# Moving the constant-one row of the router's transposed activations to another engine, in a raw-semaphore ViT block (embedding, causal attention, top-2 MoE)

A Trainium2 kernel in raw Bass, reviewed for correctness before it was run.

## The reference

~~~python
import numpy as np
import jax
import jax.numpy as jnp
def _softmax(x, axis=-1):
    return jax.nn.softmax(x, axis=axis)
def _gelu(x):
    return jax.nn.gelu(x, approximate=True)
def _silu(x):
    return jax.nn.silu(x)
def _sigmoid(x):
    return jax.nn.sigmoid(x)
def _layernorm(x, axis=-1, eps=1e-05):
    m = jnp.mean(x, axis=axis, keepdims=True)
    v = jnp.var(x, axis=axis, keepdims=True)
    return (x - m) / jnp.sqrt(v + eps)
def _scatter_add(tgt, idx, src, axis=0):
    return tgt.at[idx].add(src)
def _segment_sum(src, seg, n):
    return jax.ops.segment_sum(src, seg, n)
kernel_name = 'mk_vit_tower_cls_d1_tok_img768_r4_fd944c'
def setup_inputs(seed: int=0):
    np.random.seed(seed)
    _w = jnp.asarray
    def _rec_inputs():
        import jax
        import jax.numpy as jnp
        _rk = jax.random.key(seed)
        x = -0.000356955 + 1 * jax.random.normal(jax.random.fold_in(_rk, 1), (16, 3, 96, 96), jnp.float32)
        cls_tok = 0.02 * jax.random.normal(jax.random.fold_in(_rk, 5), (1, 1, 192), jnp.float32)
        return (x, cls_tok)
    x, cls_tok = _rec_inputs()
    def _L0_tok_setup():
        import jax, jax.numpy as jnp
        import numpy as np
        PATCH = 16
        key = jax.random.key(seed)
        k1, k2, k3 = jax.random.split(key, 3)
        x = jax.random.normal(k1, (128, 3, 224, 224), dtype=jnp.float32)
        W = jax.random.normal(k2, (192, 3, PATCH, PATCH), dtype=jnp.float32) * 0.02
        b = jax.random.normal(k3, (192,), dtype=jnp.float32) * 0.02
        return {'x': x, 'W': W, 'b': b}
    _L0_tok_all = _L0_tok_setup()
    _L0_tok_in = {k: v for k, v in _L0_tok_all.items() if k in ('W', 'b')}
    del _L0_tok_all
    def _L0_attn_setup():
        import jax, jax.numpy as jnp
        import numpy as np
        MODEL_DIM = 192
        HEADS = 12
        HEAD_DIM = MODEL_DIM // HEADS
        SEQ = 512
        def _rope_tables(seq_len, d):
            i = np.arange(d // 2, dtype=np.float64)
            theta = 10000.0 ** (-2.0 * i / d)
            m = np.arange(1, seq_len + 1, dtype=np.float64)[:, None]
            m_theta = np.repeat(m * theta[None, :], 2, axis=-1)
            return (jnp.asarray(np.cos(m_theta), jnp.float32), jnp.asarray(np.sin(m_theta), jnp.float32))
        def _shuffle(x):
            b, t, d = x.shape
            xp = x.reshape(b, t, d // 2, 2)
            xp = jnp.stack([-xp[..., 1], xp[..., 0]], axis=-1)
            return xp.reshape(b, t, d)
        def _rope(x, cos, sin):
            t = x.shape[-2]
            return x * cos[:t][None] + _shuffle(x) * sin[:t][None]
        key = jax.random.key(seed)
        kx, kq, kk, kv, ko = jax.random.split(key, 5)
        x = jax.random.normal(kx, (4, SEQ, MODEL_DIM), jnp.float32)
        std = 0.02
        W_q = jax.random.normal(kq, (MODEL_DIM, MODEL_DIM), jnp.float32) * std
        W_k = jax.random.normal(kk, (MODEL_DIM, MODEL_DIM), jnp.float32) * std
        W_v = jax.random.normal(kv, (MODEL_DIM, MODEL_DIM), jnp.float32) * std
        W_o = jax.random.normal(ko, (MODEL_DIM, MODEL_DIM), jnp.float32) * std
        return {'x': x, 'W_q': W_q, 'W_k': W_k, 'W_v': W_v, 'W_o': W_o}
    _L0_attn_all = _L0_attn_setup()
    _L0_attn_in = {k: v for k, v in _L0_attn_all.items() if k in ('W_q', 'W_k', 'W_v', 'W_o')}
    del _L0_attn_all
    def _L0_ffn_setup():
        import jax, jax.numpy as jnp
        import numpy as np
        B, T, D = (4, 512, 192)
        E, F, K = (8, 4 * 192, 2)
        key = jax.random.key(seed)
        ks = jax.random.split(key, 5)
        s = 0.02
        return {'x': jax.random.normal(ks[0], (B, T, D), dtype=jnp.float32), 'Wg': jax.random.normal(ks[1], (D, E), dtype=jnp.float32) * s, 'bg': jnp.zeros((E,), dtype=jnp.float32), 'W1': jax.random.normal(ks[2], (E, D, F), dtype=jnp.float32) * s, 'b1': jnp.zeros((E, F), dtype=jnp.float32), 'W2': jax.random.normal(ks[3], (E, F, D), dtype=jnp.float32) * s, 'b2': jnp.zeros((E, D), dtype=jnp.float32)}
    _L0_ffn_all = _L0_ffn_setup()
    _L0_ffn_in = {k: v for k, v in _L0_ffn_all.items() if k in ('Wg', 'bg', 'W1', 'b1', 'W2', 'b2')}
    del _L0_ffn_all
    return {'x': x, 'cls_tok': cls_tok, 'L0_tok_W': _L0_tok_in['W'], 'L0_tok_b': _L0_tok_in['b'], 'L0_attn_W_q': _L0_attn_in['W_q'], 'L0_attn_W_k': _L0_attn_in['W_k'], 'L0_attn_W_v': _L0_attn_in['W_v'], 'L0_attn_W_o': _L0_attn_in['W_o'], 'L0_ffn_Wg': _L0_ffn_in['Wg'], 'L0_ffn_bg': _L0_ffn_in['bg'], 'L0_ffn_W1': _L0_ffn_in['W1'], 'L0_ffn_b1': _L0_ffn_in['b1'], 'L0_ffn_W2': _L0_ffn_in['W2'], 'L0_ffn_b2': _L0_ffn_in['b2']}
def reference(x, cls_tok, L0_tok_W, L0_tok_b, L0_attn_W_q, L0_attn_W_k, L0_attn_W_v, L0_attn_W_o, L0_ffn_Wg, L0_ffn_bg, L0_ffn_W1, L0_ffn_b1, L0_ffn_W2, L0_ffn_b2):
    import jax
    import jax.numpy as jnp
    def _L0_tok_ref(x, W, b):
        import jax, jax.numpy as jnp
        import numpy as np
        PATCH = 16
        B, C, H, Wd = x.shape
        E = W.shape[0]
        p = PATCH
        xp = x.reshape(B, C, H // p, p, Wd // p, p)
        out = jnp.einsum('bchpwq,ecpq->bhwe', xp, W) + b
        return out.reshape(B, H // p * (Wd // p), E)
    def _L0_attn_ref(x, W_q, W_k, W_v, W_o):
        import jax, jax.numpy as jnp
        import numpy as np
        MODEL_DIM = 192
        HEADS = 12
        HEAD_DIM = MODEL_DIM // HEADS
        SEQ = 512
        def _rope_tables(seq_len, d):
            i = np.arange(d // 2, dtype=np.float64)
            theta = 10000.0 ** (-2.0 * i / d)
            m = np.arange(1, seq_len + 1, dtype=np.float64)[:, None]
            m_theta = np.repeat(m * theta[None, :], 2, axis=-1)
            return (jnp.asarray(np.cos(m_theta), jnp.float32), jnp.asarray(np.sin(m_theta), jnp.float32))
        def _shuffle(x):
            b, t, d = x.shape
            xp = x.reshape(b, t, d // 2, 2)
            xp = jnp.stack([-xp[..., 1], xp[..., 0]], axis=-1)
            return xp.reshape(b, t, d)
        def _rope(x, cos, sin):
            t = x.shape[-2]
            return x * cos[:t][None] + _shuffle(x) * sin[:t][None]
        b, t, d = x.shape
        cos, sin = _rope_tables(t, d)
        Q = _rope(x @ W_q.T, cos, sin)
        K = _rope(x @ W_k.T, cos, sin)
        V = x @ W_v.T
        Qh = Q.reshape(b, t, HEADS, HEAD_DIM)
        Kh = K.reshape(b, t, HEADS, HEAD_DIM)
        Vh = V.reshape(b, t, HEADS, HEAD_DIM)
        scores = jnp.einsum('bthd,bshd->bhts', Qh, Kh) / jnp.sqrt(jnp.float32(HEAD_DIM))
        mask = jnp.triu(jnp.ones((t, t), bool), k=1)
        scores = jnp.where(mask[None, None], -jnp.inf, scores)
        attn = jax.nn.softmax(scores, axis=-1)
        out = jnp.einsum('bhts,bshd->bthd', attn, Vh).reshape(b, t, d)
        return out @ W_o.T
    def _L0_ffn_ref(x, Wg, bg, W1, b1, W2, b2):
        import jax, jax.numpy as jnp
        import numpy as np
        B, T, D = (4, 512, 192)
        E, F, K = (8, 4 * 192, 2)
        b, t, d = x.shape
        x_flat = x.reshape(-1, d)
        n = x_flat.shape[0]
        gates = jax.nn.softmax(x_flat @ Wg + bg, axis=-1)
        topk_g, topk_i = jax.lax.top_k(gates, K)
        combine = jnp.zeros((n, W1.shape[0]), dtype=gates.dtype)
        combine = combine.at[jnp.arange(n)[:, None], topk_i].add(topk_g)
        h = jnp.einsum('nd,edf->enf', x_flat, W1) + b1[:, None, :]
        h = jax.nn.gelu(h, approximate=False)
        y = jnp.einsum('enf,efd->end', h, W2) + b2[:, None, :]
        out = jnp.einsum('ne,end->nd', combine, y)
        return out.reshape(b, t, d)
    h = _L0_tok_ref(x, L0_tok_W, L0_tok_b)
    h = jnp.concatenate([jnp.broadcast_to(cls_tok, (h.shape[0], 1, h.shape[2])), h], axis=1)
    h = h + _L0_attn_ref(_layernorm(h, axis=-1), L0_attn_W_q, L0_attn_W_k, L0_attn_W_v, L0_attn_W_o)
    h = h + _L0_ffn_ref(_layernorm(h, axis=-1), L0_ffn_Wg, L0_ffn_bg, L0_ffn_W1, L0_ffn_b1, L0_ffn_W2, L0_ffn_b2)
    return h
_drawn_inputs = setup_inputs
def setup_inputs(seed=0):
    import zlib
    import numpy as np
    out = dict(_drawn_inputs(seed))
    spreads = {'L0_ffn_bg': (0.0, 0.292), 'L0_ffn_b1': (0.0, 0.584), 'L0_ffn_b2': (0.0, 0.1)}
    factors = {'L0_attn_W_q': 8.0, 'L0_attn_W_k': 8.0}
    for name, (base, spread) in spreads.items():
        noise = np.random.default_rng([zlib.crc32(name.encode()), seed]).standard_normal(out[name].shape)
        drawn = base * np.exp(spread * noise) if base else spread * noise
        out[name] = jnp.asarray(drawn.astype(out[name].dtype))
    for name, factor in factors.items():
        out[name] = (out[name] * factor).astype(out[name].dtype)
    return out
~~~

## The kernel before

This version failed with a data race:

~~~text
RaceCondition: Serialization hazard (Pool instruction with Q7 core 0 writing SBUF partitions 64-79 then Pool instruction with Q7 core 4 writing SBUF partitions 64-79): the earlier instruction is Pool instruction #6 and engine Pool is only synchronized with Pool instructions through #5 when the current instruction issues; two Q7 cores both reading, or both writing, the same 16 SBUF partitions at the same time can corrupt data and hang the Pool engine (seen on trn2 hardware). Make the Pool engine wait for the earlier instruction's completion before it issues the current one.
Earlier instruction:
I-96 :  PL Memset wait:S[ones_ready]>=1 out=[dt.float32@hn2tb_set+37888:[[592, 1], [1, 592]]] mode=Const constant=1065353216  update:S[ones_ready]++1
Current instruction:
I-98 :  PL TensorTensor wait:S[rope_ready]>=1 out=[dt.float32@qk_set:[[2304, 111], [1, 384]]] in=[dt.float32@ropec_set:[[768, 111], [1, 384]], dt.float32@ropes_set:[[768, 111], [1, 384]]] op=AluOpType.add  update:S[qk_ready]++1
~~~

~~~python
import concourse.bass as bass
from concourse import mybir
from contextlib import ExitStack
F32 = mybir.dt.float32
BF16 = mybir.dt.bfloat16
FP16 = mybir.dt.float16
U32 = mybir.dt.uint32
ALU = mybir.AluOpType
ACT = mybir.ActivationFunctionType
AX = mybir.AxisListType
IMAGES = 16
SEQ = 37
GROUP = 3
TOK = GROUP * SEQ
N = IMAGES * SEQ
TILES = -(-N // TOK)
ROWS = [min(TOK, N - t * TOK) for t in range(TILES)]
D = 192
DA, DB = 128, D - 128
HEADS, HD = 12, 16
HG = 4
GROUPS = HEADS // HG
KC = 6
E = 8
F = 768
FC = F // 128
HALF = N // 2
EPS = 1e-5
def vit_block(nc, patches, w_tok, tok_rows, tok_sel, w_qkv_a, w_qkv_b, rope_cos, rope_sin, mask,
              ident, ident_half, head_mask, w_o_a, w_o_b, w_g_a, w_g_b, iota8, w1_a, w1_b, b1, w2, b2, out):
    ctx = ExitStack()
    with ctx:
        def sb(name, shape, dt=F32):
            return ctx.enter_context(nc.sbuf_tensor(name, shape, dt))
        def sem(name):
            return ctx.enter_context(nc.semaphore(name))
        bank = [ctx.enter_context(nc.psum_tensor(f"bank{i}", [128, 512], F32)) for i in range(8)]
        wtok_sb = sb("wtok_sb", [128, KC, D])
        tokrows_sb = sb("tokrows_sb", [2, D])
        toksel_sb = sb("toksel_sb", [2, N])
        wqkva_sb = sb("wqkva_sb", [DA, 3 * D])
        wqkvb_sb = sb("wqkvb_sb", [DB, 3 * D])
        cos_sb = sb("cos_sb", [TOK, D])
        sin_sb = sb("sin_sb", [TOK, D])
        mask_sb = sb("mask_sb", [TOK, TOK], BF16)
        ident_sb = sb("ident_sb", [128, 128])
        identh_sb = sb("identh_sb", [128, 128], BF16)
        headmask_sb = sb("headmask_sb", [128, 8])
        woa_sb = sb("woa_sb", [DA, D])
        wob_sb = sb("wob_sb", [DB, D])
        wga_sb = sb("wga_sb", [DA, E])
        wgb_sb = sb("wgb_sb", [DB + 1, E])
        iota_sb = sb("iota_sb", [128, E])
        w1a_sb = sb("w1a_sb", [DA, E, F])
        w1b_sb = sb("w1b_sb", [DB, E, F])
        b1_sb = sb("b1_sb", [128, E * FC])
        w2_sb = sb("w2_sb", [128, E, FC, D])
        b2_sb = sb("b2_sb", [E, D])
        h = sb("h", [TOK, TILES, D])
        stats = sb("stats", [TOK, TILES, 6])
        mv = sb("mv", [TOK, TILES, 2])
        veps = sb("veps", [TOK, TILES])
        lnv = sb("lnv", [TOK, TILES])
        r0 = sb("r0", [TOK, TILES])
        r1 = sb("r1", [TOK, TILES])
        r2 = sb("r2", [TOK, TILES])
        rstd = sb("rstd", [TOK, TILES])
        hn = sb("hn", [TOK, TILES, D])
        hnta = sb("hnta", [DA, 2, TOK])
        hntb = sb("hntb", [DB, 2, TOK])
        ropec = sb("ropec", [TOK, 2, 2 * D])
        ropes = sb("ropes", [TOK, 2, 2 * D])
        qk = sb("qk", [TOK, TILES, 2 * D])
        vp = sb("vp", [TOK, TILES, 3, HEADS, HD + 1], BF16)
        vr = sb("vr", [TOK, 2, D])
        qta = sb("qta", [DA, 2, TOK])
        qtb = sb("qtb", [DB, 2, TOK])
        kbda = sb("kbda", [DA, 2, 8, TOK])
        kbdb = sb("kbdb", [DB, 2, 4, TOK])
        smax = sb("smax", [TOK, 2, HEADS])
        pth = sb("pth", [TOK, 2, HEADS, TOK], FP16)
        ptl = sb("ptl", [TOK, 2, HEADS, TOK], FP16)
        rsum = sb("rsum", [TOK, 2, HEADS])
        ao = sb("ao", [TOK, 2, D])
        aota = sb("aota", [DA, 2, TOK])
        aotb = sb("aotb", [DB, 2, TOK])
        hn2ta = sb("hn2ta", [DA, N])
        hn2tb = sb("hn2tb", [DB + 1, N])
        gmax = sb("gmax", [TOK, TILES, 8])
        gidx = sb("gidx", [TOK, TILES, 8], U32)
        gidxf = sb("gidxf", [TOK, TILES, 8])
        gneg = sb("gneg", [TOK, TILES])
        gexp = sb("gexp", [TOK, TILES, 8])
        gsum = sb("gsum", [TOK, TILES])
        grec = sb("grec", [TOK, TILES])
        gate = sb("gate", [TOK, TILES, 2])
        comb2 = sb("comb2", [TOK, TILES, 2, E])
        comb = sb("comb", [TOK, TILES, E])
        combt = sb("combt", [E, 2, TOK])
        with nc.sbuf_tensor("x_sb", [128, TILES, KC, TOK], F32) as x_sb, \
                nc.sbuf_tensor("sd", [TOK, 2, HEADS, TOK], F32) as sd, \
                nc.sbuf_tensor("probs", [TOK, 2, HEADS, TOK], F32) as pe_:
            pass
        ht = sb("ht", [128, 2, FC, N])
        ld_x = [sem(f"ld_x{t}") for t in range(TILES)]
        ld_embed = sem("ld_embed")
        ld_attn = sem("ld_attn")
        ld_const = sem("ld_const")
        ld_moe = sem("ld_moe")
        embed_done = sem("embed_done")
        h_copied = sem("h_copied")
        veps_ready = sem("veps_ready")
        r0_ready = sem("r0_ready")
        hn_ready = sem("hn_ready")
        hnt_done = sem("hnt_done")
        hnt_copied = sem("hnt_copied")
        qk_done = sem("qk_done")
        v_done = sem("v_done")
        rope_ready = sem("rope_ready")
        qk_ready = sem("qk_ready")
        v1_ready = sem("v1_ready")
        vr_ready = sem("vr_ready")
        v2_ready = sem("v2_ready")
        v3_ready = sem("v3_ready")
        ones_ready = sem("ones_ready")
        qkt_done = sem("qkt_done")
        qt_copied = sem("qt_copied")
        kbd_ready = sem("kbd_ready")
        s_done = sem("s_done")
        sd_ready = sem("sd_ready")
        p_ready = sem("p_ready")
        pt_done = sem("pt_done")
        pth_ready = sem("pth_ready")
        ptl_ready = sem("ptl_ready")
        pv_done = sem("pv_done")
        ao_ready = sem("ao_ready")
        aot_done = sem("aot_done")
        aot_copied = sem("aot_copied")
        wo_done = sem("wo_done")
        h2_ready = sem("h2_ready")
        lg_done = sem("lg_done")
        gneg_ready = sem("gneg_ready")
        gexp_ready = sem("gexp_ready")
        comb_ready = sem("comb_ready")
        combt_done = sem("combt_done")
        combt_copied = sem("combt_copied")
        bias_done = sem("bias_done")
        l1_done = sem("l1_done")
        gelu_done = sem("gelu_done")
        l2_done = sem("l2_done")
        y_added = sem("y_added")
        dve_step = sem("dve_step")
        act_step = sem("act_step")
        stored = sem("stored")
        block = ctx.enter_context(nc.Block())
        @block.sync
        def _(sp):
            sp.dma_start(x_sb[:, 0], patches[0]).then_inc(ld_x[0], 16)
            sp.dma_start(wtok_sb[:, :, :], w_tok).then_inc(ld_embed, 16)
            sp.dma_start(tokrows_sb[:, :], tok_rows).then_inc(ld_embed, 16)
            sp.dma_start(toksel_sb[:, :], tok_sel).then_inc(ld_embed, 16)
            for t in range(1, TILES):
                sp.dma_start(x_sb[:, t], patches[t]).then_inc(ld_x[t], 16)
            sp.dma_start(ident_sb[:, :], ident).then_inc(ld_const, 16)
            sp.dma_start(identh_sb[:, :], ident_half).then_inc(ld_const, 16)
            for dst, src in ((wqkva_sb, w_qkv_a), (wqkvb_sb, w_qkv_b), (cos_sb, rope_cos), (sin_sb, rope_sin),
                             (mask_sb, mask), (headmask_sb, head_mask), (woa_sb, w_o_a), (wob_sb, w_o_b),
                             (wga_sb, w_g_a), (wgb_sb, w_g_b), (iota_sb, iota8)):
                sp.dma_start(dst[:, :], src).then_inc(ld_attn, 16)
            sp.dma_start(w1a_sb[:, :, :], w1_a).then_inc(ld_moe, 16)
            sp.dma_start(w1b_sb[:, :, :], w1_b).then_inc(ld_moe, 16)
            sp.dma_start(b1_sb[:, :], b1).then_inc(ld_moe, 16)
            sp.dma_start(w2_sb[:, :, :, :], w2).then_inc(ld_moe, 16)
            sp.dma_start(b2_sb[:, :], b2).then_inc(ld_moe, 16)
            for t in range(TILES):
                n = ROWS[t]
                sp.wait_ge(y_added, E * TILES - TILES + t + 1)
                sp.dma_start(out[t * TOK:t * TOK + n, :], h[0:n, t, :]).then_inc(stored, 16)
            sp.wait_ge(stored, 16 * TILES)
        ATTN_LOADS = 16 * 11
        @block.gpsimd
        def _(pool):
            nc.gpsimd.memset(vp[:, :, 0, :, HD:HD + 1], 1.0).then_inc(ones_ready, 1)
            pool.wait_ge(ones_ready, 1)
            nc.gpsimd.memset(hn2tb[DB:DB + 1, :], 1.0).then_inc(ones_ready, 1)
            for t in range(TILES):
                n = ROWS[t]
                pool.wait_ge(rope_ready, t + 1)
                nc.gpsimd.tensor_tensor(qk[0:n, t, :], ropec[0:n, t % 2, :], ropes[0:n, t % 2, :], ALU.add)\
                    .then_inc(qk_ready, 1)
                pool.wait_ge(v2_ready, t + 1)
                nc.gpsimd.tensor_tensor(vp[0:n, t, 2, :, 0:HD],
                                        vr[0:n, t % 2, :].rearrange("p (h d) -> p h d", d=HD),
                                        vp[0:n, t, 1, :, 0:HD], ALU.subtract).then_inc(v3_ready, 1)
        @block.tensor
        def _(pe):
            mm = nc.tensor.matmul
            tr = nc.tensor.transpose
            pe.wait_ge(ld_embed, 48)
            for t in range(TILES):
                n = ROWS[t]
                pe.wait_ge(ld_x[t], 16)
                for k in range(KC):
                    mm(bank[t][0:n, 0:D], x_sb[:, t, k, 0:n], wtok_sb[:, k, :], start=(k == 0), stop=False)
                mm(bank[t][0:n, 0:D], toksel_sb[:, t * TOK:t * TOK + n], tokrows_sb[:, :], start=False, stop=True)\
                    .then_inc(embed_done, 1)
            def turn(src, bk, n, t):
                tr(bk[0:DA, 0:n], src[0:n, t, 0:DA], ident_sb[0:n, 0:n])
                return tr(bk[0:DB, 128:128 + n], src[0:n, t, DA:D], ident_sb[0:n, 0:n])
            def normal_t(t):
                pe.wait_ge(hn_ready, t + 1)
                pe.wait_ge(h_copied, min(TILES, 5 + t))
                if t >= 2:
                    pe.wait_ge(hnt_copied, t - 1)
                turn(hn, bank[4 + t % 2], ROWS[t], t).then_inc(hnt_done, 1)
            def project(t):
                n, b = ROWS[t], t % 2
                pe.wait_ge(hnt_copied, t + 1)
                if t >= 2:
                    pe.wait_ge(rope_ready, t - 1)
                for j, (a, w) in enumerate(((hnta, wqkva_sb), (hntb, wqkvb_sb))):
                    last = mm(bank[6 + b][0:n, 0:2 * D], a[:, b, 0:n], w[:, 0:2 * D], start=(j == 0), stop=(j == 1))
                last.then_inc(qk_done, 1)
                if t >= 2:
                    pe.wait_ge(vr_ready, t - 1)
                    pe.wait_ge(v1_ready, t - 1)
                for j, (a, w) in enumerate(((hnta, wqkva_sb), (hntb, wqkvb_sb))):
                    last = mm(bank[2 + b][0:n, 0:D], a[:, b, 0:n], w[:, 2 * D:3 * D], start=(j == 0), stop=(j == 1))
                last.then_inc(v_done, 1)
            pe.wait_ge(ld_const, 32)
            pe.wait_ge(ld_attn, ATTN_LOADS)
            normal_t(0)
            for t in range(TILES):
                if t + 1 < TILES:
                    normal_t(t + 1)
                project(t)
            def qk_t(t):
                n = ROWS[t]
                pe.wait_ge(qk_ready, t + 1)
                if t == 0:
                    pe.wait_ge(rope_ready, TILES - 1)
                else:
                    pe.wait_ge(kbd_ready, t)
                    pe.wait_ge(qt_copied, t)
                for i, c in enumerate((0, D)):
                    tr(bank[6][0:DA, TOK * i:TOK * i + n], qk[0:n, t, c:c + DA], ident_sb[0:n, 0:n])
                    last = tr(bank[6][0:DB, TOK * (2 + i):TOK * (2 + i) + n], qk[0:n, t, c + DA:c + D],
                              ident_sb[0:n, 0:n])
                last.then_inc(qkt_done, 1)
            def scores(t):
                n, b = ROWS[t], t % 2
                pe.wait_ge(kbd_ready, t + 1)
                pe.wait_ge(qt_copied, t + 1)
                for g in range(GROUPS):
                    if t >= 1:
                        pe.wait_ge(sd_ready, GROUPS * (t - 1) + g + 1)
                    elif g == 2:
                        pe.wait_ge(vr_ready, TILES - 1)
                        pe.wait_ge(v1_ready, TILES - 1)
                    q, k = (qta[:, b, 0:n], kbda[:, b, HG * g:HG * g + HG, 0:n]) if g < 2 else \
                           (qtb[:, b, 0:n], kbdb[:, b, :, 0:n])
                    o = bank[g][0:n, 0:HG * TOK].rearrange("p (h s) -> p h s", s=TOK)[:, :, 0:n]
                    mm(o, q, k, start=True, stop=False)
                    mm(o, identh_sb[0:n, 0:n], mask_sb[0:n, 0:n].unsqueeze(1).to_broadcast([n, HG, n]),
                       start=False, stop=True).then_inc(s_done, 1)
            def probs_t(t):
                n, b = ROWS[t], t % 2
                for g in range(GROUPS):
                    i = GROUPS * t + g
                    pe.wait_ge(p_ready, i + 1)
                    if i >= 2:
                        pe.wait_ge(ptl_ready, i - 1)
                    elif i == 0:
                        pe.wait_ge(vr_ready, TILES)
                        pe.wait_ge(v1_ready, TILES)
                    for j in range(HG):
                        last = tr(bank[3 + i % 2][0:n, TOK * j:TOK * j + n], pe_[0:n, b, HG * g + j, 0:n],
                                  ident_sb[0:n, 0:n])
                    last.then_inc(pt_done, 1)
            def values(t):
                n, b = ROWS[t], t % 2
                pe.wait_ge(v3_ready, t + 1)
                if t == 0:
                    pe.wait_ge(ones_ready, 1)
                    pe.wait_ge(rope_ready, TILES)
                else:
                    pe.wait_ge(ao_ready, t)
                for hd in range(HEADS):
                    if hd % HG == 0:
                        pe.wait_ge(ptl_ready, GROUPS * t + hd // HG + 1)
                    c = hd * (HD + 1)
                    for i, (p, part) in enumerate(((pth, 0), (ptl, 0), (pth, 1), (ptl, 1), (pth, 2))):
                        w = HD + (part == 0)
                        last = mm(bank[7][0:n, c:c + w], p[0:n, b, hd, 0:n], vp[0:n, t, part, hd, 0:w],
                                  start=(i == 0), stop=(i == 4))
                last.then_inc(pv_done, 1)
            def attended_t(t):
                pe.wait_ge(ao_ready, t + 1)
                if t >= 1:
                    pe.wait_ge(h2_ready, t)
                b = t % 2
                n = ROWS[t]
                tr(bank[5][0:DA, 0:n], ao[0:n, b, 0:DA], ident_sb[0:n, 0:n])
                tr(bank[5][0:DB, 128:128 + n], ao[0:n, b, DA:D], ident_sb[0:n, 0:n]).then_inc(aot_done, 1)
            def out_project(t):
                n, b = ROWS[t], t % 2
                pe.wait_ge(aot_copied, t + 1)
                mm(bank[5][0:n, 256:256 + D], aota[:, b, 0:n], woa_sb[:, :], start=True, stop=False)
                mm(bank[5][0:n, 256:256 + D], aotb[:, b, 0:n], wob_sb[:, :], start=False, stop=True)\
                    .then_inc(wo_done, 1)
            qk_t(0)
            for i in range(TILES + 2):
                if i + 1 < TILES:
                    qk_t(i + 1)
                if i < TILES:
                    scores(i)
                if 2 <= i:
                    attended_t(i - 2)
                if 1 <= i <= TILES:
                    probs_t(i - 1)
                    values(i - 1)
                if 2 <= i:
                    out_project(i - 2)
            for t in range(TILES):
                n = ROWS[t]
                pe.wait_ge(hn_ready, TILES + t + 1)
                if t >= 2:
                    pe.wait_ge(hnt_copied, TILES + t - 1)
                turn(hn, bank[t % 2], n, t).then_inc(hnt_done, 1)
                pe.wait_ge(hnt_copied, TILES + t + 1)
                if t == 0:
                    pe.wait_ge(ones_ready, 2)
                if t >= 2:
                    pe.wait_ge(comb_ready, t - 1)
                o = bank[2 + t % 2][0:n, 0:E]
                mm(o, hn2ta[:, t * TOK:t * TOK + n], wga_sb[:, :], start=True, stop=False)
                mm(o, hn2tb[:, t * TOK:t * TOK + n], wgb_sb[:, :], start=False, stop=True).then_inc(lg_done, 1)
            pe.wait_ge(ld_moe, 80)
            for t in range(TILES):
                n, b = ROWS[t], t % 2
                pe.wait_ge(comb_ready, t + 1)
                if t >= 2:
                    pe.wait_ge(combt_copied, t - 1)
                tr(bank[4 + b][0:E, 0:n], comb[0:n, t, :], ident_sb[0:n, 0:n]).then_inc(combt_done, 1)
                pe.wait_ge(combt_copied, t + 1)
                if t >= 2:
                    pe.wait_ge(h2_ready, TILES + t - 1)
                mm(bank[6 + b][0:n, 0:D], combt[:, b, 0:n], b2_sb[:, :], start=True, stop=True).then_inc(bias_done, 1)
            pe.wait_ge(h2_ready, 2 * TILES)
            for e in range(E):
                for half in range(2):
                    for f in range(FC):
                        i = (e * 2 + half) * FC + f
                        if i >= 4:
                            pe.wait_ge(gelu_done, i - 3)
                        o = bank[i % 4][:, 0:HALF]
                        cols = slice(half * HALF, half * HALF + HALF)
                        mm(o, w1a_sb[:, e, f * 128:f * 128 + 128], hn2ta[:, cols], start=True, stop=False)
                        mm(o, w1b_sb[:, e, f * 128:f * 128 + 128], hn2tb[0:DB, cols], start=False, stop=True)\
                            .then_inc(l1_done, 1)
                for t in range(TILES):
                    n = ROWS[t]
                    i = e * TILES + t
                    if t == 0:
                        pe.wait_ge(gelu_done, (e + 1) * 2 * FC)
                    if i >= 4:
                        pe.wait_ge(y_added, i - 3)
                    for f in range(FC):
                        last = mm(bank[4 + i % 4][0:n, 0:D], ht[:, e % 2, f, t * TOK:t * TOK + n], w2_sb[:, e, f, :],
                                  start=(f == 0), stop=(f == FC - 1))
                    last.then_inc(l2_done, 1)
        @block.scalar
        def _(act):
            fn = nc.scalar.activation
            steps = [0]
            def step(ins):
                steps[0] += 1
                ins.then_inc(act_step, 1)
                act.wait_ge(act_step, steps[0])
            def norm_root(t, rnd):
                n = ROWS[t]
                act.wait_ge(veps_ready, rnd * TILES + t + 1)
                step(fn(lnv[0:n, t:t + 1], veps[0:n, t:t + 1], ACT.Ln))
                fn(r0[0:n, t:t + 1], lnv[0:n, t:t + 1], ACT.Exp, scale=-0.5).then_inc(r0_ready, 1)
            def copy_normal_t(t, da, dbuf, rnd, bk):
                n = ROWS[t]
                act.wait_ge(hnt_done, rnd * TILES + t + 1)
                fn(da, bk[0:DA, 0:n], ACT.Copy)
                fn(dbuf, bk[0:DB, 128:128 + n], ACT.Copy).then_inc(hnt_copied, 1)
            for t in range(TILES + 1):
                if t < TILES:
                    n = ROWS[t]
                    act.wait_ge(embed_done, t + 1)
                    fn(h[0:n, t, :], bank[t][0:n, 0:D], ACT.Copy).then_inc(h_copied, 1)
                if t >= 1:
                    norm_root(t - 1, 0)
            def first_t(t):
                if t >= 2:
                    act.wait_ge(v_done, t - 1)
                copy_normal_t(t, hnta[:, t % 2, 0:ROWS[t]], hntb[:, t % 2, 0:ROWS[t]], 0, bank[4 + t % 2])
            def v_parts(t):
                n, b = ROWS[t], t % 2
                act.wait_ge(v_done, t + 1)
                fn(vp[0:n, t, 0, :, 0:HD], bank[2 + b][0:n, 0:D].rearrange("p (h d) -> p h d", d=HD), ACT.Copy)\
                    .then_inc(v1_ready, 1)
                act.wait_ge(vr_ready, t + 1)
                fn(vp[0:n, t, 1, :, 0:HD], vr[0:n, b, :].rearrange("p (h d) -> p h d", d=HD), ACT.Copy)\
                    .then_inc(v2_ready, 1)
            first_t(0)
            for t in range(TILES):
                if t + 1 < TILES:
                    first_t(t + 1)
                v_parts(t)
            def copy_q(t):
                n, b = ROWS[t], t % 2
                act.wait_ge(qkt_done, t + 1)
                if t >= 2:
                    act.wait_ge(s_done, GROUPS * (t - 1))
                fn(qta[:, b, 0:n], bank[6][0:DA, 0:n], ACT.Copy)
                fn(qtb[:, b, 0:n], bank[6][0:DB, 2 * TOK:2 * TOK + n], ACT.Copy).then_inc(qt_copied, 1)
            def exps(t, g):
                n, b = ROWS[t], t % 2
                act.wait_ge(sd_ready, GROUPS * t + g + 1)
                if t >= 2:
                    act.wait_ge(pt_done, GROUPS * (t - 2) + g + 1)
                fn(pe_[0:n, b, HG * g:HG * g + HG, 0:n], sd[0:n, b, HG * g:HG * g + HG, 0:n], ACT.Exp,
                   scale=float(HD) ** -0.5).then_inc(p_ready, 1)
            def high(t, g):
                n, b = ROWS[t], t % 2
                i = GROUPS * t + g
                act.wait_ge(pt_done, i + 1)
                if t >= 2:
                    act.wait_ge(pv_done, t - 1)
                fn(pth[0:n, b, HG * g:HG * g + HG, 0:n],
                   bank[3 + i % 2][0:n, 0:HG * TOK].rearrange("p (h s) -> p h s", s=TOK)[:, :, 0:n], ACT.Copy)\
                    .then_inc(pth_ready, 1)
            def copy_attended(t):
                n, b = ROWS[t], t % 2
                act.wait_ge(aot_done, t + 1)
                if t >= 2:
                    act.wait_ge(wo_done, t - 1)
                fn(aota[:, b, 0:n], bank[5][0:DA, 0:n], ACT.Copy)
                fn(aotb[:, b, 0:n], bank[5][0:DB, 128:128 + n], ACT.Copy).then_inc(aot_copied, 1)
            copy_q(0)
            for i in range(TILES + 2):
                if i + 1 < TILES:
                    copy_q(i + 1)
                if i >= 2:
                    copy_attended(i - 2)
                if i < TILES:
                    exps(i, 0)
                    exps(i, 1)
                if 1 <= i <= TILES:
                    high(i - 1, 0)
                if i < TILES:
                    exps(i, 2)
                if 1 <= i <= TILES:
                    high(i - 1, 1)
                    high(i - 1, 2)
            for t in range(TILES):
                norm_root(t, 1)
            for t in range(TILES):
                n = ROWS[t]
                c = slice(t * TOK, t * TOK + n)
                copy_normal_t(t, hn2ta[:, c], hn2tb[0:DB, c], 1, bank[t % 2])
            for t in range(TILES):
                n = ROWS[t]
                act.wait_ge(gneg_ready, t + 1)
                fn(gexp[0:n, t, :], gmax[0:n, t, :], ACT.Exp, bias=gneg[0:n, t:t + 1],
                   accum_out=gsum[0:n, t:t + 1]).then_inc(gexp_ready, 1)
            for t in range(TILES):
                n, b = ROWS[t], t % 2
                act.wait_ge(combt_done, t + 1)
                if t >= 2:
                    act.wait_ge(bias_done, t - 1)
                fn(combt[:, b, 0:n], bank[4 + b][0:E, 0:n], ACT.Copy).then_inc(combt_copied, 1)
            act.wait_ge(ld_moe, 80)
            for e in range(E):
                for half in range(2):
                    for f in range(FC):
                        i = (e * 2 + half) * FC + f
                        act.wait_ge(l1_done, i + 1)
                        if e >= 2 and half == 0 and f == 0:
                            act.wait_ge(l2_done, (e - 1) * TILES)
                        fn(ht[:, e % 2, f, half * HALF:half * HALF + HALF], bank[i % 4][:, 0:HALF], ACT.Gelu,
                           bias=b1_sb[:, e * FC + f:e * FC + f + 1]).then_inc(gelu_done, 1)
        @block.vector
        def _(dve):
            v = nc.vector
            steps = [0]
            def step(ins):
                steps[0] += 1
                ins.then_inc(dve_step, 1)
                dve.wait_ge(dve_step, steps[0])
            def norm_stats(t):
                n = ROWS[t]
                step(v.bn_stats(stats[0:n, t, :], h[0:n, t, :]))
                step(v.bn_aggr(mv[0:n, t, :], stats[0:n, t, :]))
                v.tensor_scalar(veps[0:n, t:t + 1], mv[0:n, t, 1:2], EPS, None, ALU.add).then_inc(veps_ready, 1)
            def norm_apply(t, rnd):
                n = ROWS[t]
                c = slice(t, t + 1)
                dve.wait_ge(r0_ready, rnd * TILES + t + 1)
                step(v.scalar_tensor_tensor(out=r1[0:n, c], in0=r0[0:n, c], scalar=veps[0:n, c], in1=r0[0:n, c],
                                            op0=ALU.mult, op1=ALU.mult))
                step(v.tensor_scalar(r2[0:n, c], r1[0:n, c], -0.5, 1.5, ALU.mult, ALU.add))
                step(v.tensor_tensor(rstd[0:n, c], r2[0:n, c], r0[0:n, c], ALU.mult))
                v.tensor_scalar(hn[0:n, t, :], h[0:n, t, :], mv[0:n, t, 0:1], rstd[0:n, c], ALU.subtract, ALU.mult)\
                    .then_inc(hn_ready, 1)
            for t in range(TILES + 1):
                if t < TILES:
                    dve.wait_ge(h_copied, t + 1)
                    norm_stats(t)
                if t >= 1:
                    norm_apply(t - 1, 0)
            dve.wait_ge(ld_attn, ATTN_LOADS)
            for t in range(TILES):
                n, b = ROWS[t], t % 2
                dve.wait_ge(qk_done, t + 1)
                if t >= 2:
                    dve.wait_ge(qk_ready, t - 1)
                x = bank[6 + b][0:n, 0:2 * D].rearrange("p (a c) -> p a c", a=2)
                v.tensor_tensor(ropec[0:n, b, :].rearrange("p (a c) -> p a c", a=2), x,
                                cos_sb[0:n, :].unsqueeze(1).to_broadcast([n, 2, D]), ALU.mult)
                x = bank[6 + b][0:n, 0:2 * D].rearrange("p (c s) -> p c s", s=2)
                y = ropes[0:n, b, :].rearrange("p (c s) -> p c s", s=2)
                sn = sin_sb[0:n, :].rearrange("p (c s) -> p c s", s=2)
                for a in range(2):
                    for s in range(2):
                        cs = slice(a * D // 2, (a + 1) * D // 2)
                        last = v.tensor_tensor(y[:, cs, s], x[:, cs, 1 - s], sn[:, :, s], ALU.mult)
                last.then_inc(rope_ready, 1)
                dve.wait_ge(v_done, t + 1)
                dve.wait_ge(v1_ready, t + 1)
                if t >= 2:
                    dve.wait_ge(v3_ready, t - 1)
                v.tensor_tensor(vr[0:n, b, :].rearrange("p (h d) -> p h d", d=HD),
                                bank[2 + b][0:n, 0:D].rearrange("p (h d) -> p h d", d=HD),
                                vp[0:n, t, 0, :, 0:HD], ALU.subtract).then_inc(vr_ready, 1)
            def spread_k(t):
                n, b = ROWS[t], t % 2
                dve.wait_ge(qkt_done, t + 1)
                dve.wait_ge(qt_copied, t + 1)
                if t >= 2:
                    dve.wait_ge(s_done, GROUPS * (t - 1))
                v.tensor_tensor(kbda[:, b, :, 0:n], bank[6][0:DA, TOK:TOK + n].unsqueeze(1).to_broadcast([DA, 8, n]),
                                headmask_sb[0:DA, :].unsqueeze(2).to_broadcast([DA, 8, n]), ALU.mult)
                v.tensor_tensor(kbdb[:, b, :, 0:n],
                                bank[6][0:DB, 3 * TOK:3 * TOK + n].unsqueeze(1).to_broadcast([DB, 4, n]),
                                headmask_sb[0:DB, 0:4].unsqueeze(2).to_broadcast([DB, 4, n]), ALU.mult)\
                    .then_inc(kbd_ready, 1)
            def less_max(t):
                n, b = ROWS[t], t % 2
                for g in range(GROUPS):
                    hs = slice(HG * g, HG * g + HG)
                    dve.wait_ge(s_done, GROUPS * t + g + 1)
                    if t >= 2:
                        dve.wait_ge(p_ready, GROUPS * (t - 2) + g + 1)
                    s = bank[g][0:n, 0:HG * TOK].rearrange("p (h s) -> p h s", s=TOK)[:, :, 0:n]
                    step(v.tensor_reduce(smax[0:n, b, hs], s, AX.X, ALU.max))
                    v.tensor_tensor(sd[0:n, b, hs, 0:n], s, smax[0:n, b, hs].unsqueeze(2).to_broadcast([n, HG, n]),
                                    ALU.subtract).then_inc(sd_ready, 1)
            def low(t):
                n, b = ROWS[t], t % 2
                for g in range(GROUPS):
                    i = GROUPS * t + g
                    hs = slice(HG * g, HG * g + HG)
                    dve.wait_ge(pth_ready, i + 1)
                    if t >= 2:
                        dve.wait_ge(pv_done, t - 1)
                    v.tensor_tensor(ptl[0:n, b, hs, 0:n],
                                    bank[3 + i % 2][0:n, 0:HG * TOK].rearrange("p (h s) -> p h s", s=TOK)[:, :, 0:n],
                                    pth[0:n, b, hs, 0:n], ALU.subtract).then_inc(ptl_ready, 1)
            def norm_out(t):
                n, b = ROWS[t], t % 2
                dve.wait_ge(pv_done, t + 1)
                if t >= 2:
                    dve.wait_ge(aot_done, t - 1)
                o = bank[7][0:n, 0:HEADS * (HD + 1)].rearrange("p (h d) -> p h d", d=HD + 1)
                step(v.reciprocal(rsum[0:n, b, :], o[:, :, HD]))
                v.tensor_tensor(ao[0:n, b, :].rearrange("p (h d) -> p h d", d=HD), o[:, :, 0:HD],
                                rsum[0:n, b, :].unsqueeze(2).to_broadcast([n, HEADS, HD]), ALU.mult)\
                    .then_inc(ao_ready, 1)
            def residual(t):
                n = ROWS[t]
                dve.wait_ge(wo_done, t + 1)
                v.tensor_tensor(h[0:n, t, :], bank[5][0:n, 256:256 + D], h[0:n, t, :], ALU.add).then_inc(h2_ready, 1)
            spread_k(0)
            for i in range(TILES + 2):
                if i + 1 < TILES:
                    spread_k(i + 1)
                if i < TILES:
                    less_max(i)
                if 1 <= i <= TILES:
                    low(i - 1)
                    norm_out(i - 1)
                if i >= 2:
                    residual(i - 2)
            dve.wait_ge(h2_ready, TILES)
            for t in range(TILES):
                norm_stats(t)
            for t in range(TILES):
                norm_apply(t, 1)
            for t in range(TILES):
                n = ROWS[t]
                lg = bank[2 + t % 2][0:n, 0:E]
                dve.wait_ge(lg_done, t + 1)
                step(v.max(gmax[0:n, t, :], lg))
                v.tensor_scalar(gneg[0:n, t:t + 1], gmax[0:n, t, 0:1], -1.0, None, ALU.mult).then_inc(gneg_ready, 1)
                step(v.max_index(gidx[0:n, t, :], gmax[0:n, t, :], lg))
                step(v.tensor_copy(gidxf[0:n, t, :], gidx[0:n, t, :]))
                dve.wait_ge(gexp_ready, t + 1)
                step(v.reciprocal(grec[0:n, t:t + 1], gsum[0:n, t:t + 1]))
                step(v.tensor_scalar(gate[0:n, t, :], gexp[0:n, t, 0:2], grec[0:n, t:t + 1], None, ALU.mult))
                for j in range(2):
                    last = v.tensor_scalar(comb2[0:n, t, j, :], iota_sb[0:n, :], gidxf[0:n, t, j:j + 1],
                                           gate[0:n, t, j:j + 1], ALU.is_equal, ALU.mult)
                step(last)
                v.tensor_tensor(comb[0:n, t, :], comb2[0:n, t, 0, :], comb2[0:n, t, 1, :], ALU.add)\
                    .then_inc(comb_ready, 1)
            for t in range(TILES):
                n = ROWS[t]
                dve.wait_ge(bias_done, t + 1)
                v.tensor_tensor(h[0:n, t, :], bank[6 + t % 2][0:n, 0:D], h[0:n, t, :], ALU.add).then_inc(h2_ready, 1)
            dve.wait_ge(h2_ready, 2 * TILES)
            for e in range(E):
                for t in range(TILES):
                    n = ROWS[t]
                    i = e * TILES + t
                    dve.wait_ge(l2_done, i + 1)
                    if e >= 1:
                        dve.wait_ge(y_added, i - TILES + 1)
                    v.scalar_tensor_tensor(out=h[0:n, t, :], in0=bank[4 + i % 4][0:n, 0:D],
                                           scalar=comb[0:n, t, e:e + 1], in1=h[0:n, t, :],
                                           op0=ALU.mult, op1=ALU.add).then_inc(y_added, 1)
def constants():
    import numpy as np
    bf16 = mybir.dt.np(BF16)
    i = np.arange(D // 2, dtype=np.float64)
    theta = 10000.0 ** (-2.0 * i / D)
    m_theta = np.repeat(np.arange(1, SEQ + 1, dtype=np.float64)[:, None] * theta[None, :], 2, axis=-1)
    pos = np.arange(TOK) % SEQ
    sign = np.where(np.arange(D) % 2 == 0, -1.0, 1.0)
    img = np.arange(TOK) // SEQ
    allowed = (img[:, None] == img[None, :]) & (pos[None, :] <= pos[:, None])
    tok = np.arange(N)
    return {
        "tok_sel": np.stack([tok % SEQ != 0, tok % SEQ == 0]).astype(np.float32),
        "rope_cos": np.cos(m_theta).astype(np.float32)[pos],
        "rope_sin": (np.sin(m_theta).astype(np.float32)[pos] * sign).astype(np.float32),
        "mask": np.where(allowed, 0.0, -1e30).astype(bf16),
        "ident": np.eye(128, dtype=np.float32),
        "ident_half": np.eye(128, dtype=np.float32).astype(bf16),
        "head_mask": (np.arange(128)[:, None] // HD == np.arange(8)[None, :]).astype(np.float32),
        "iota8": np.tile(np.arange(E, dtype=np.float32), (128, 1)),
    }
def laid_out(x, cls_tok, L0_tok_W, L0_tok_b, L0_attn_W_q, L0_attn_W_k, L0_attn_W_v, L0_attn_W_o, L0_ffn_Wg,
             L0_ffn_bg, L0_ffn_W1, L0_ffn_b1, L0_ffn_W2, L0_ffn_b2):
    import numpy as np
    a = [np.asarray(v) for v in (x, cls_tok, L0_tok_W, L0_tok_b, L0_attn_W_q, L0_attn_W_k, L0_attn_W_v, L0_attn_W_o,
                                 L0_ffn_Wg, L0_ffn_bg, L0_ffn_W1, L0_ffn_b1, L0_ffn_W2, L0_ffn_b2)]
    x, cls_tok, wt, bt, wq, wk, wv, wo, wg, bg, w1, b1, w2, b2 = a
    p = 16
    g = x.shape[2] // p
    cols = np.zeros((TILES * TOK, KC * 128), x.dtype).reshape(TILES * TOK, -1)
    body = x.reshape(IMAGES, 3, g, p, g, p).transpose(0, 2, 4, 1, 3, 5).reshape(IMAGES, g * g, -1)
    cols[:N].reshape(IMAGES, SEQ, -1)[:, 1:] = body
    wqkv = np.concatenate([wq.T, wk.T, wv.T], axis=1)
    return {
        "patches": cols.reshape(TILES, TOK, KC, 128).transpose(0, 3, 2, 1),
        "w_tok": wt.reshape(D, KC, 128).transpose(2, 1, 0),
        "tok_rows": np.stack([bt, cls_tok.reshape(D)]),
        "w_qkv_a": wqkv[:DA], "w_qkv_b": wqkv[DA:],
        "w_o_a": wo.T[:DA], "w_o_b": wo.T[DA:],
        "w_g_a": wg[:DA], "w_g_b": np.concatenate([wg[DA:], bg[None]]),
        "w1_a": w1[:, :DA].transpose(1, 0, 2), "w1_b": w1[:, DA:].transpose(1, 0, 2),
        "b1": b1.reshape(E * FC, 128).T,
        "w2": w2.reshape(E, FC, 128, D).transpose(2, 0, 1, 3),
        "b2": b2,
    }
_INS = ["patches", "w_tok", "tok_rows", "tok_sel", "w_qkv_a", "w_qkv_b", "rope_cos", "rope_sin", "mask", "ident",
        "ident_half", "head_mask", "w_o_a", "w_o_b", "w_g_a", "w_g_b", "iota8", "w1_a", "w1_b", "b1", "w2", "b2"]
def kernel(**inputs):
    import numpy as np
    import concourse.bacc as bacc
    from concourse.bass_utils import run_bass_kernel_spmd
    nc = bacc.Bacc("TRN2", target_bir_lowering=False, num_devices=1)
    given = {**constants(), **laid_out(**inputs)}
    arrays, args = {}, []
    for name in _INS:
        a = np.ascontiguousarray(given[name])
        arrays[f"in_{name}"] = a
        args.append(nc.dram_tensor(f"in_{name}", a.shape, mybir.dt.from_np(a.dtype), kind="ExternalInput").ap())
    out = nc.dram_tensor("out_y", (N, D), F32, kind="ExternalOutput").ap()
    vit_block(nc, *args, out)
    r = run_bass_kernel_spmd(nc, [arrays], core_ids=[0])
    return r.results[0]["out_y"].reshape(IMAGES, SEQ, D)
~~~

## The change

The kernel computes patch embedding, one rotary causal attention layer and a dense-evaluated top-2 mixture of experts for 16 images of 37 tokens, in six tiles of up to 111 tokens, with hand-placed semaphores between the five engines. The change has the Vector engine, at the start of its program, write the row of ones in `hn2tb` that folds the router bias into the logits matmul. A new semaphore, `row_ready`, tells the Tensor engine the row is there. GpSimd keeps only the ones column of `vp` and its two elementwise jobs, so all of its instructions start at partition 0 and each Q7 core stays on its own 16 partitions.

~~~diff
--- before.py
+++ after.py
@@ -122,8 +122,9 @@
         vr_ready = sem("vr_ready")
         v2_ready = sem("v2_ready")
         v3_ready = sem("v3_ready")
         ones_ready = sem("ones_ready")
+        row_ready = sem("row_ready")
         qkt_done = sem("qkt_done")
         qt_copied = sem("qt_copied")
         kbd_ready = sem("kbd_ready")
         s_done = sem("s_done")
@@ -180,10 +181,8 @@
         ATTN_LOADS = 16 * 11
         @block.gpsimd
         def _(pool):
             nc.gpsimd.memset(vp[:, :, 0, :, HD:HD + 1], 1.0).then_inc(ones_ready, 1)
-            pool.wait_ge(ones_ready, 1)
-            nc.gpsimd.memset(hn2tb[DB:DB + 1, :], 1.0).then_inc(ones_ready, 1)
             for t in range(TILES):
                 n = ROWS[t]
                 pool.wait_ge(rope_ready, t + 1)
                 nc.gpsimd.tensor_tensor(qk[0:n, t, :], ropec[0:n, t % 2, :], ropes[0:n, t % 2, :], ALU.add)\
@@ -328,9 +327,9 @@
                     pe.wait_ge(hnt_copied, TILES + t - 1)
                 turn(hn, bank[t % 2], n, t).then_inc(hnt_done, 1)
                 pe.wait_ge(hnt_copied, TILES + t + 1)
                 if t == 0:
-                    pe.wait_ge(ones_ready, 2)
+                    pe.wait_ge(row_ready, 1)
                 if t >= 2:
                     pe.wait_ge(comb_ready, t - 1)
                 o = bank[2 + t % 2][0:n, 0:E]
                 mm(o, hn2ta[:, t * TOK:t * TOK + n], wga_sb[:, :], start=True, stop=False)
@@ -506,8 +505,9 @@
                 step(v.tensor_scalar(r2[0:n, c], r1[0:n, c], -0.5, 1.5, ALU.mult, ALU.add))
                 step(v.tensor_tensor(rstd[0:n, c], r2[0:n, c], r0[0:n, c], ALU.mult))
                 v.tensor_scalar(hn[0:n, t, :], h[0:n, t, :], mv[0:n, t, 0:1], rstd[0:n, c], ALU.subtract, ALU.mult)\
                     .then_inc(hn_ready, 1)
+            v.memset(hn2tb[DB:DB + 1, :], 1.0).then_inc(row_ready, 1)
             for t in range(TILES + 1):
                 if t < TILES:
                     dve.wait_ge(h_copied, t + 1)
                     norm_stats(t)
~~~

## The check

The check is the build for the chip, then a run in the instruction-level simulator with its race detector on. The run must end, and the outputs must be finite and agree with the reference within bounds. The ways it can end:

A. it passes
B. a data race: two accesses to the same memory (SBUF, PSUM or DRAM) that nothing orders, a PSUM bank conflict among them
C. a semaphore race: a wait that different increments can meet, or an increment or clear that is not ordered with a wait and can change what the wait sees
D. deadlock or hang: instructions wait on each other for ever, whether the build finds the cycle, the simulator stops, or the run times out
E. NaN or inf turns up in an output or on the way
F. wrong values: finite, but they differ from the reference by more than the check allows
G. a read of memory that was never written or still holds another tile's data, or an access out of bounds
H. the build refuses the kernel: no space, an operand or instruction that the hardware rules do not allow, or a check of the builder such as low-precision accumulation
I. the chip stops the program with an error

## The review, before the run

**The changed lines.**
- `v.memset(hn2tb[DB:DB + 1, :], 1.0).then_inc(row_ready, 1)` writes partition 64 only. ACT writes `hn2tb[0:DB, c]`, which is disjoint.
- The first reader of the row is the router matmul, behind `pe.wait_ge(row_ready, 1)`. There is one increment and one wait.
- `ones_ready` now reaches only 1, and its remaining wait in `values` asks for 1.
- Every remaining Pool operand starts at partition 0. Core k therefore keeps partitions 16k to 16k+15, the mapping the Trainium skill's GPSIMD Engine Reference gives. The reported core 0 / core 4 clash is gone, and the dropped `pool.wait_ge(ones_ready, 1)` protected nothing else.
- The `vp` memset touches column HD only. ACT and Pool write columns 0:HD.

**Embedding and projection.** Found safe.
- Banks 4 and 5 are reused only after `h_copied` reaches `min(TILES, 5 + t)`.
- Banks 6 and 7 are guarded by `rope_ready`; banks 2 and 3 by `vr_ready` and `v1_ready`.
- `ropec`/`ropes` wait on `qk_ready`. `vr` waits on `v3_ready`, which follows `v2_ready`.

**Attention.** Found safe.
- Bank 6: DVE waits `qt_copied` before reading, so ACT and DVE never read it together. PE waits `kbd_ready` and `qt_copied`.
- Banks 0–2 wait `sd_ready`. Banks 3 and 4 wait `ptl_ready`, and `low` itself waits `pth_ready`.
- Bank 5 waits `h2_ready` and `aot_copied`. Bank 7 waits `ao_ready`.
- `sd`, `probs`, `pth`, `ptl`, `qta` and `kbda` are double-buffered, each with a wait two tiles back.
- The interleaved order of PE, ACT and DVE over `range(TILES + 2)` closes: every wait in trip i is met in trip i-1 or earlier in trip i.
- Masked scores become exp(-2.5e29) = 0, so no NaN. Groups in bank 7 finish one after another, so clearing the written-bits loses no sum.

**Router: the place that deserves the least trust.** TILES = 6. Each PE trip does `turn` (increments `hnt_done`), waits `hnt_copied`, then `if t >= 2: pe.wait_ge(comb_ready, t - 1)`, then the logits. The round starts with `hnt_done` at 6.
- PE trips 0 and 1 complete and `lg_done` is 2. In trip 2, `turn` brings `hnt_done` to 9 and ACT copies it. PE then waits for `comb_ready >= 1`.
- DVE tile 0 runs `max`, `gneg`, `max_index` and the index copy. It then stops at `dve.wait_ge(gexp_ready, t + 1)`, needing 1. Its `comb_ready` increment comes after that.
- ACT's exponentials sit in a separate loop, after the whole loop of `copy_normal_t(t, hn2ta[:, c], hn2tb[0:DB, c], 1, bank[t % 2])`. With t = 3 that helper waits `hnt_done >= 6 + 3 + 1 = 10`.
- The tenth increment is PE's `turn` in trip 3, which is behind the `comb_ready` wait of trip 2.

PE waits for DVE, DVE for ACT, and ACT for PE. No other engine increments `comb_ready`, `gexp_ready` or `hnt_done`, and each queue issues in order, so the cycle cannot break. SP is also left waiting on `y_added`. The change does not touch these lines. The earlier run stopped at tile 0's `qk` add, long before this phase.

**After the router.** `ht` overlays `x_sb`, `sd` and part of `probs`. Its first write is behind `l1_done`, which follows their last PE reads. The layout, RoPE signs, patch order and top-2 combination match the reference, but the program does not get that far.

**Earlier failures.** No unordered access turned up before the router, and the build already accepted almost the same instructions. A detector complaint in attention is the main alternative.

Chances: A 2%, B 5%, C 1%, D 88%, E 1%, F 1%, G 1%, H 1%, I 0%.

Forecast: D

## The result

The version deadlocked.

~~~text
DeadlockException: Deadlock detected!
simulate(): machine quiescent with 35 timeline(s) still parked — deadlock:
  core 0 I-1849: parked on SemWait { wait: SyncWait { sync_type: semaphore, id: 115, ant_name: Some("hnt_done"), wait_mode: sem_ge_imm, wait_value: Some(10), wait_reg: None }, receive_overhead_ns: 8 }
  core 0 I-1850: parked on DeviceAcquire { device: Engine { engine: Activation, component: WAIT_STAGE }, role: OTHER, parts: DeviceParts { mask: 65535, mode: 0 } }
  core 0 I-1852: parked on DeviceAcquire { device: Engine { engine: Activation, component: WAIT_STAGE }, role: OTHER, parts: DeviceParts { mask: 65535, mode: 0 } }
  core 0 I-1853: parked on DeviceAcquire { device: Engine { engine: Activation, component: WAIT_STAGE }, role: OTHER, parts: DeviceParts { mask: 65535, mode: 0 } }
  core 0 I-1855: parked on DeviceAcquire { device: Engine { engine: Activation, component: WAIT_STAGE }, role: OTHER, parts: DeviceParts { mask: 65535, mode: 0 } }
  core 0 I-1856: parked on DeviceAcquire { device: Engine { engine: Activation, component: WAIT_STAGE }, role: OTHER, parts: DeviceParts { mask: 65535, mode: 0 } }
  core 0 I-1858: parked on DeviceAcquire { device: Engine { engine: Activation, component: WAIT_STAGE }, role: OTHER, parts: DeviceParts { mask: 65535, mode: 0 } }
  core 0 I-1860: parked on DeviceAcquire { device: Engine { engine: Activation, component: WAIT_STAGE }, role: OTHER, parts: DeviceParts { mask: 65535, mode: 0 } }
  core 0 I-1862: parked on DeviceAcquire { device: Engine { engine: Activation, component: WAIT_STAGE }, role: OTHER, parts: DeviceParts { mask: 65535, mode: 0 } }
  core 0 I-1864: parked on DeviceAcquire { device: Engine { engine: Activation, component: ISSUE_QUEUE }, role: OTHER, parts: DeviceParts { mask: 65535, mode: 0 } }
  core 0 I-1864: parked on DeviceAcquire { device: Engine { engine: Activation, component: SEQ }, role: OTHER, parts: DeviceParts { mask: 65535, mode: 0 } }
  core 0 I-2522: parked on SemWait { wait: SyncWait { sync_type: semaphore, id: 144, ant_name: Some("gexp_ready"), wait_mode: sem_ge_imm, wait_value: Some(1), wait_reg: None }, receive_overhead_ns: 7 }
  core 0 I-2524: parked on DeviceAcquire { device: Engine { engine: DVE, component: WAIT_STAGE }, role: OTHER, parts: DeviceParts { mask: 65535, mode: 0 } }
  core 0 I-2526: parked on DeviceAcquire { device: Engine { engine: DVE, component: WAIT_STAGE }, role: OTHER, parts: DeviceParts { mask: 65535, mode: 0 } }
[cut]
~~~

## The repair

A later version passed the same check. Against the failing version:

~~~diff
--- before.py
+++ after.py
@@ -458,15 +458,16 @@
                     high(i - 1, 2)
             for t in range(TILES):
                 norm_root(t, 1)
-            for t in range(TILES):
-                n = ROWS[t]
-                c = slice(t * TOK, t * TOK + n)
-                copy_normal_t(t, hn2ta[:, c], hn2tb[0:DB, c], 1, bank[t % 2])
-            for t in range(TILES):
-                n = ROWS[t]
-                act.wait_ge(gneg_ready, t + 1)
-                fn(gexp[0:n, t, :], gmax[0:n, t, :], ACT.Exp, bias=gneg[0:n, t:t + 1],
-                   accum_out=gsum[0:n, t:t + 1]).then_inc(gexp_ready, 1)
+            for t in range(TILES + 1):
+                if t < TILES:
+                    n = ROWS[t]
+                    c = slice(t * TOK, t * TOK + n)
+                    copy_normal_t(t, hn2ta[:, c], hn2tb[0:DB, c], 1, bank[t % 2])
+                if t >= 1:
+                    n, u = ROWS[t - 1], t - 1
+                    act.wait_ge(gneg_ready, t)
+                    fn(gexp[0:n, u, :], gmax[0:n, u, :], ACT.Exp, bias=gneg[0:n, u:u + 1],
+                       accum_out=gsum[0:n, u:u + 1]).then_inc(gexp_ready, 1)
             for t in range(TILES):
                 n, b = ROWS[t], t % 2
                 act.wait_ge(combt_done, t + 1)
~~~

## Why

**The fault.** Three engines each run the router phase in an order that fits alone but closes a cycle together. N is 592 and TOK is 111, so TILES is 6 and `hnt_done` enters the phase at 6.

Code order on each engine:
- **PE, trip t:** `turn(...)` raises `hnt_done` to 6 + t + 1. PE then waits for `hnt_copied`, then `if t >= 2: pe.wait_ge(comb_ready, t - 1)`, then issues the logits matmuls. The turn of trip 3 stands after the `comb_ready` wait of trip 2.
- **ACT:** one whole loop of `copy_normal_t(..., 1, bank[t % 2])`, whose waits on `hnt_done` are 7, 8, … 12. The exponentials that raise `gexp_ready` stand in a second loop after it.
- **DVE, tile 0:** `gneg_ready` rises, then `dve.wait_ge(gexp_ready, t + 1)` asks for 1. The first increment of `comb_ready` stands after that wait.

**Order of events.** PE trips 0 and 1 finish. In trip 2 the turn makes `hnt_done` 9, ACT copies that tile, and PE stops for `comb_ready >= 1`. DVE has passed the logits of tile 0 and stops for `gexp_ready >= 1`. ACT goes on to t = 3 of its copy loop and stops for 6 + 3 + 1 = 10. The tenth increment is behind PE's wait. So PE waits for DVE, DVE for ACT, and ACT for PE.

**The message agrees.** I-1849 is parked on `hnt_done` with value 10. Only `copy_normal_t` waits on that semaphore on ACT, and its first round never asks for more than 6, so this is t = 3 of the second round. I-2522 is parked on `gexp_ready` with value 1, which only tile 0 of the DVE loop asks for. The entries parked on `WAIT_STAGE`, `ISSUE_QUEUE` and `SEQ` of the same engines are queued up behind those waits.

PE's own line is not in the part printed, but its place follows. ACT has passed the wait for 9, so PE's turn of trip 2 is done. The turn of trip 3 is not. Between the two, `hnt_copied >= 9` is met by ACT's copy of t = 2. `hn_ready` is already 12, because DVE's `norm_apply` loop precedes its router loop. Only `comb_ready >= 1` is left.

**The repair.** It merges the two ACT loops, so the order becomes copy 0, copy 1, exp 0, copy 2, exp 1, and so on to exp 5. Now exp t-2 stands before copy t. PE's wait for `comb_ready >= t - 1` in trip t depends on exp t-2, which depends on the logits of trip t-2 and, by ACT's order, on copy t-1, whose turn PE issues in trip t-1. ACT's copy t depends on PE's turn in trip t, which depends at most on exp t-3. Every dependency points backwards, so the cycle is gone. This is a cure: no wait was dropped. The wait that keeps PE from overwriting `bank[2 + t % 2]` before DVE has used the logits is still there. The `u = t - 1` indexing and `act.wait_ge(gneg_ready, t)` ask for the same value as before for each tile.

**What has nothing to do with it.** The new `row_ready` semaphore, the DVE memset and the removed Pool memset are not in the cycle. The conflicting loops stood unchanged in the version before, which stopped at the Pool add waiting on `rope_ready >= 1`, long before the router. The later version keeps the memset change and passes, so the check finds no fault in that change.

## On a chip

It would hang a chip too; no chip run is shown. Each engine has its own instruction stream and waits only through semaphores (the Trainium skill's architecture overview), ScalarE and VectorE queues are strict FIFO, and TensorE only pulls weight loads ahead (its TensorE page), so no engine could step past its wait. By the skill's page on debugging hangs, an unsatisfiable set of waits is a usual cause of a hang, and the run would end in the execution timeout.

## The review in hindsight

The review was right in letter and cause. The deciding step was to count the second round with its base of 6 and set three program orders side by side: PE's `comb_ready` wait in trip 2, DVE's wait on `gexp_ready` before it raises `comb_ready`, and ACT's exponentials in a loop behind all six copies. Its predicted stopping values, `hnt_done` 10 and `gexp_ready` 1, are those in the tool's message. It also saw that the changed lines had no part in the cycle, and that the earlier run had ended too soon to reach it.

One line is inexact. The review says the first write of `ht` "follows their last PE reads" for `x_sb`, `sd` and `probs`. But `sd` is read by ACT in `exps`, not by PE. The ordering still holds, because ACT itself writes `ht` later and PE waits on `p_ready` from those reads, so the conclusion stands.

## What to carry to other kernels

When a fix removes an early failure, check the phases that the earlier run never reached, even if the diff does not touch them. For engines that pass tiles around a ring, write out each engine's order of waits and increments and compare the trip at which each one stops. Where one engine runs a stage in a separate loop over all tiles, check whether another engine in the ring waits, before it has fed that whole loop, for a result that the first engine makes only after the loop. Here six tiles were more than PE let through; interleaving the two stages on ACT was the cure that ran.
